# A change to a kernel

A Trainium2 kernel in raw Bass. Each change is traced through the code before it is run; then its result is given, and at the end why.

## The inputs

From the reference program:

~~~python
kernel_name = 'mk_adj_preln_d1_adj_r2_35d757'
~~~

The reference program's inputs, by name, type and shape:

~~~text
x: float32 [64, 128, 512]
adj: float32 [64, 128, 128]
L0_gnn_n2e_q_w: float32 [512, 512]
L0_gnn_n2e_q_b: float32 [512]
L0_gnn_n2e_k_w: float32 [512, 512]
L0_gnn_n2e_k_b: float32 [512]
L0_gnn_n2e_v_w: float32 [512, 512]
L0_gnn_n2e_v_b: float32 [512]
L0_gnn_e2n_q_w: float32 [512, 512]
L0_gnn_e2n_q_b: float32 [512]
L0_gnn_e2n_k_w: float32 [512, 512]
L0_gnn_e2n_k_b: float32 [512]
L0_gnn_e2n_v_w: float32 [512, 512]
L0_gnn_e2n_v_b: float32 [512]
L0_gnn_norm1_g: float32 [512]
L0_gnn_norm1_b: float32 [512]
L0_gnn_norm2_g: float32 [512]
L0_gnn_norm2_b: float32 [512]
L0_gnn_norm3_g: float32 [512]
L0_gnn_norm3_b: float32 [512]
L0_gnn_ffn_w1: float32 [2048, 512]
L0_gnn_ffn_b1: float32 [2048]
L0_gnn_ffn_w2: float32 [512, 2048]
L0_gnn_ffn_b2: float32 [512]
~~~

## The kernel

This version passes the check below. Parts that the changes do not touch are left out, as marked.

~~~python
from contextlib import ExitStack
import concourse.bass as bass
from concourse import mybir
F32 = mybir.dt.float32
F32R = mybir.dt.float32r
BF16 = mybir.dt.bfloat16
ALU = mybir.AluOpType
ACT = mybir.ActivationFunctionType
AX = mybir.AxisListType
P = 128
D = 512
KT = D // P
H = 8
HD = D // H
HU = H // 2
HV = HD + 1
GB = 4
R = GB * P
DF = 2048
FT = DF // P
LN_EPS = 1e-5
SCALE = HD ** -0.5
MASKED = -1e30
# ... lines 24 to 78 stand in the diff
            out.append(("load_h", 0, 1))
            if not last:
                out.extend([("load_x", 0), ("load_x", 1)])
        if v >= 2 and v % 2 == 0:
            nb = v // 2 + 1
            if nb < GB:
                out.append(("load_h", layer, nb))
            elif layer == 0:
                out.append(("load_h", 1, 0))
            elif not last:
                out.append(("load_h", 2, 0))
        if not last and layer == 1 and v in (2, 4, 6):
            out.append(("mask", 1, v // 2 - 1))
        if not last and u == 15:
            out.append(("keep_stats",))
# ... lines 94 to 129 stand in the diff
    eng.wait_ge(sem, value)
def wait_alone(eng, sem, value):
    if isinstance(value, int) and value <= 0:
        return
    eng.wait_ge(sem, value)
    eng.nop(nofuse=True)
def attention_pass(nc, x, adj, w, cols, rows_in, n2):
    ngroups = x.shape[0] // GB
    W_ORDER = ["q", "k", "v", "q2", "ek", "ev"]
    COL = {"q": 0, "k": 1, "q2": 2, "ek": 3, "g1": 4, "b1": 5}
    x_v = x.rearrange("(g b) p d -> g b p d", b=GB)
    n2_v = n2.rearrange("(g b) p d -> g b p d", b=GB)
    adj_v = adj.rearrange("(g b) i j -> g i b j", b=GB)
    def graph(view, g, b):
        if isinstance(g, int):
            return view[g, b]
        return view[bass.ds(g, 1), b].rearrange("o p d -> (o p) d")
    ctx = ExitStack()
    with ctx:
        def sb(name, shape, dt=F32):
            return ctx.enter_context(nc.sbuf_tensor(name, shape, dt))
        def sem(name):
            return ctx.enter_context(nc.semaphore(name))
        w_hi = {k: sb(f"w_{k}_hi", [P, KT, D], F32R) for k in W_ORDER}
        w_lo = {k: sb(f"w_{k}_lo", [P, KT, D], F32R) for k in W_ORDER}
        hT_hi, hT_lo = sb("hT_hi", [P, KT, R], F32R), sb("hT_lo", [P, KT, R], F32R)
        eT_hi, eT_lo = sb("eT_hi", [P, KT, R], F32R), sb("eT_lo", [P, KT, R], F32R)
        proj = {k: sb(f"proj_{k}", [P, KT, R]) for k in ("q", "k", "q2", "ek")}
# ... lines 158 to 166 stand in the diff
        mask = sb("mask", [P, GB, P], BF16)
        ident = sb("ident", [P, P])
        ident_b = sb("ident_b", [P, P], BF16)
# ... lines 170 to 179 stand in the diff
        ps_probT, ps_turn = bank[6], bank[7]
        s_const = sem("s_const")
        s_ident0, s_ident = sem("s_ident0"), sem("s_ident")
        s_ones = sem("s_ones")
        s_stage = [sem(f"s_stage{i}") for i in range(2)]
        s_matvec = sem("s_matvec")
# ... lines 186 to 193 left out
        s_scores, s_peak, s_shift, s_exp = sem("s_scores"), sem("s_peak"), sem("s_shift"), sem("s_exp")
        s_pt, s_pt_evac = sem("s_pt"), sem("s_pt_evac")
        s_av, s_recip, s_norm, s_add = sem("s_av"), sem("s_recip"), sem("s_norm"), sem("s_add")
        s_tile = sem("s_tile")
        s_evac = [sem(f"s_evac{i}") for i in range(2)]
        s_turn, s_turn_hi, s_turn_lo = sem("s_turn"), sem("s_turn_hi"), sem("s_turn_lo")
# ... lines 200 to 208 stand in the diff
        def parity_heads(ap, par):
            return ap.rearrange("p (j two d) -> p two j d", two=2, d=HD)[:, par]
        def run_groups(eng, body):
            body(0, True, False)
            with eng.Fori(1, ngroups - 1) as g:
                body(g, False, False)
            body(ngroups - 1, False, True)
        block = ctx.enter_context(nc.Block())
        @block.sync
        def _(sp):
            def load_x(g, b):
                sp.dma_start(x_row[b % 2][:, :], graph(x_v, g, b)).then_inc(s_xin[b % 2], 16)
            def load_h(g, b):
                sp.dma_start(h_row[b % 2][:, :], graph(x_v, g, b)).then_inc(s_hin[b % 2], 16)
            def load_adj(g):
# ... lines 224 to 230 stand in the diff
            for k, src in zip(("v", "ev"), rows_in):
                sp.dma_start(bias_row[k][:, :], src.partition_broadcast(P)).then_inc(s_const, 16)
            load_adj(0)
            stage = (proj["q2"], proj["ek"])
            for i, k in enumerate(W_ORDER):
                if i >= 2:
                    sp.wait_ge(s_wlo, i - 1)
                sp.dma_start(stage[i % 2][:, :, :], w[k].rearrange("(k p) n -> p k n", p=P)).then_inc(s_stage[i % 2], 16)
                if i < 2:
                    sp.wait_ge(s_turn, i + 1)
                    load_x(0, i + 2)
            load_h(0, 0)
            def body(g, first, last):
                for step in steps_of_group(first, last):
# ... lines 245 to 253 stand in the diff
                        unit = 8 * layer + 2 * b - 3
                        wait_alone(sp, s_add, g * UNITS + unit + 1 if not (first and unit < 0) else 0)
                        load_h(g + 1 if layer == 2 else g, b)
                    elif step[0] == "load_adj":
                        wait_alone(sp, s_mask, g * GB + GB)
                        load_adj(g + 1)
                    elif step[0] == "apply" and step[1] != 0:
                        gg, b = (g, step[2]) if step[1] == 1 else (g - 1, 3)
                        wait_alone(sp, s_apply, gg * 8 + 4 + b + 1)
                        store_n2(gg, b)
# ... lines 264 to 271 stand in the diff
            nc.gpsimd.memset(ident_b[:, :], 0.0).then_inc(s_ident0, 1)
            nc.gpsimd.memset(neg_half[:, :], -0.5).then_inc(s_ident0, 1)
            pool.wait_ge(s_ident0, 3)
            for m in (ident, ident_b):
                nc.gpsimd.affine_select(out=m[:, :], in_=m[:, :], compare_op=ALU.not_equal, fill=1.0,
                                        base=0, pattern=[[-1, P]], channel_multiplier=1).then_inc(s_ident, 1)
# ... lines 278 to 280 left out
            def norm_factors(n, mv, var, rstd, shift, s_mv, s_var, s_rstd, s_ln):
                wait_alone(pool, s_mv, n + 1)
                nc.gpsimd.tensor_scalar(var[:, :], mv[:, 1:2], LN_EPS, None, ALU.add).then_inc(s_var, 1)
                pool.wait_ge(s_var, n + 1)
                nc.gpsimd.tensor_tensor(rstd, var[:, :], neg_half[:, :], ALU.pow).then_inc(s_rstd, 1)
                wait_alone(pool, s_rstd, n + 1)
                nc.gpsimd.tensor_scalar(shift, mv[:, 0:1], rstd, -1.0, ALU.mult, ALU.mult).then_inc(s_ln, 1)
            def ln_x(n, b):
                norm_factors(n, mv_x[:, b % 2, :], var_x, ln_next[:, b, 0:1], ln_next[:, b, 1:2],
                             s_mv_x, s_var_x, s_rstd_x, s_ln_x)
# ... lines 291 to 297 stand in the diff
                ln_x(b, b)
            def body(g, first, last):
                for step in steps_of_group(first, last):
                    if step[0] == "mask":
                        b = step[2]
                        gg = g + step[1]
                        wait_alone(pool, s_scores, (gg - 1) * UNITS + 8 + 2 * b + 2)
                        make_mask(gg, b)
                    elif step[0] == "ln_x":
                        b = step[1]
                        wait_alone(pool, s_keep, g + 1)
                        ln_x(g * GB + (GB + b), b)
                    elif step[0] == "ln_row":
                        ln_rows(g * 8 + 4 * step[1] + step[2], step[2])
                    elif step[0] == "add_h":
                        u = step[1]
                        b, par = (u % 8) // 2, u % 2
# ... lines 315 to 326 stand in the diff
        def _(act):
            def relu_x(n, b):
                act.wait_ge(s_ln_x, n + 1)
                nc.scalar.activation(x_row[b % 2][:, :], x_row[b % 2][:, :], ACT.Relu, bias=ln_next[:, b, 1:2],
                                     scale=ln_next[:, b, 0:1]).then_inc(s_relu, 1)
            def turn_hi(no, kind, b):
                dst = hT_hi if kind == "h" else eT_hi
                wait(act, s_turn, no + 1)
                nc.scalar.activation(dst[:, :, b * P:(b + 1) * P], ps_turn[:, :].rearrange("p (k r) -> p k r", k=KT),
                                     ACT.Copy).then_inc(s_turn_hi, 1)
            def split_hi(i):
# ... lines 338 to 341 left out
                nc.scalar.activation(w_hi[W_ORDER[i]][:, :, :], (proj["q2"], proj["ek"])[i % 2][:, :, :],
                                     ACT.Copy).then_inc(s_whi, 1)
            def evac(no, t):
                kind, m = TILE_KIND[t]
                if kind in ("v", "ev"):
                    return
                wait(act, s_tile, no + 1)
                nc.scalar.activation(proj[kind][:, m, :], ps_tile[t % 2][:, :], ACT.Identity,
                                     bias=col[:, COL[kind], m:m + 1]).then_inc(s_evac[t % 2], 1)
            def keep():
# ... lines 352 to 359 stand in the diff
                turn_hi(b, "h", b)
                if b < 2:
                    split_hi(b)
            keep()
            split_hi(2)
            split_hi(3)
            for t in range(TILES - PRO_TILES, TILES):
                evac(t - PRO_TILES, t)
            split_hi(4)
# ... lines 369 to 375 stand in the diff
                        pt_evac(g * UNITS + step[1], step[1] % UNITS)
                    elif step[0] == "h_again":
                        layer, b = step[1:]
                        act.wait_ge(s_hin[b % 2], g * 64 + 16 * (2 * layer + b // 2 + 1))
                        act.wait_ge(s_keep, g + 1)
                        nc.scalar.activation(h_row[b % 2][:, :], h_row[b % 2][:, :], ACT.Relu, bias=ln_cur[:, b, 1:2],
                                             scale=ln_cur[:, b, 0:1]).then_inc(s_hagain, 1)
                    elif step[0] == "exp":
                        u = step[1]
                        act.wait_ge(s_shift, g * UNITS + u + 1)
                        nc.scalar.activation(prob[u % 2][:, :], prob[u % 2][:, :], ACT.Exp, scale=SCALE).then_inc(s_exp, 1)
                    elif step[0] == "evac":
                        evac(g * TILES + (PRO_TILES + step[1]), step[1])
                    elif step[0] == "apply":
                        apply(g * 8 + 4 * step[1] + step[2], step[2])
# ... lines 391 to 397 stand in the diff
            pt_evac(ngroups * UNITS - 1, UNITS - 1)
            apply(ngroups * 8 - 1, 3)
        @block.vector
        def _(dve):
# ... lines 402 to 418 stand in the diff
                nc.vector.tensor_tensor(lo[:, :, b * P:(b + 1) * P], ps_turn[:, :].rearrange("p (k r) -> p k r", k=KT),
                                        hi[:, :, b * P:(b + 1) * P].bitcast(F32), ALU.subtract).then_inc(s_turn_lo, 1)
            def split_lo(i):
                k = W_ORDER[i]
                stage = (proj["q2"], proj["ek"])[i % 2]
                if i >= 4:
                    dve.wait_ge(s_stage[i % 2], 16 * (i // 2 + 1))
                    dve.wait_ge(s_matvec, i - 3)
                    if k == "ek":
                        nc.vector.tensor_tensor(col[:, COL["ek"], :], ps_av[0][:, 0:KT], col[:, COL["ek"], :],
                                                ALU.add).then_inc(s_bias, 1)
                    else:
                        nc.vector.tensor_tensor(bias_row["ev"][:, :], ps_av[1][:, :], bias_row["ev"][:, :],
                                                ALU.add).then_inc(s_bias, 1)
                    for t in range(KT):
# ... lines 434 to 439 left out
            def evac(no, t):
                kind, b = TILE_KIND[t]
                if kind not in ("v", "ev"):
                    return
                wait(dve, s_tile, no + 1)
                nc.vector.tensor_tensor(val[kind][:, b, :, 0:HD], ps_tile[t % 2][:, :].rearrange("p (h d) -> p h d", h=H),
                                        bias_row[kind][:, :].rearrange("p (h d) -> p h d", h=H),
                                        ALU.add).then_inc(s_evac[t % 2], 1)
            dve.wait_ge(s_const, 48)
            for b in range(GB):
                ln_x(0, b, b)
                turn_lo(b, "h", b)
# ... lines 452 to 455 left out
            for t in range(TILES - PRO_TILES, TILES):
                evac(t - PRO_TILES, t)
            split_lo(4)
            split_lo(5)
            dve.wait_ge(s_bias, 2)
            def normalise(g, n, u):
                layer, b, par = (u % UNITS) // 8, (u % 8) // 2, u % 2
# ... lines 463 to 483 stand in the diff
                        n = g * UNITS + u
                        src = ps_scores[u % 2][:, :].rearrange("p (j k) -> p j k", j=HU)
                        dve.wait_ge(s_scores, n + 1)
                        nc.vector.tensor_reduce(peak[:, u % 2, :], src, AX.X, ALU.max).then_inc(s_peak, 1)
                        if not (first and u < 2):
                            dve.wait_ge(s_pt, n - 1)
                        dve.wait_ge(s_peak, n + 1)
                        nc.vector.tensor_tensor(prob[u % 2][:, :].rearrange("p (j k) -> p j k", j=HU), src,
                                                peak[:, u % 2, :].unsqueeze(2).broadcast_to([P, HU, P]),
# ... lines 493 to 495 left out
                    elif step[0] == "evac":
                        evac(g * TILES + (PRO_TILES + step[1]), step[1])
                    elif step[0] == "ln_row":
                        layer, b = step[1:]
                        ln_rows(g * 8 + 4 * layer + b, b, g * UNITS + 8 * layer + 2 * b + 1)
# ... lines 501 to 507 stand in the diff
        @block.tensor
        def _(pe):
            def turn(no, src, ready, count):
                wait(pe, ready, count)
                wait(pe, s_turn_lo, no)
                for k in range(KT):
                    last = nc.tensor.transpose(ps_turn[:, k * P:(k + 1) * P], src[:, k * P:(k + 1) * P], ident[:, :])
                last.then_inc(s_turn, 1)
            def half_tile(g, t, part):
                kind, m = TILE_KIND[t]
                hi, lo = (eT_hi, eT_lo) if kind in ("ek", "ev") else (hT_hi, hT_lo)
                if part == 0:
                    wait(pe, s_evac[t % 2], g * (TILES // 2) + (PRO_TILES // 2 + t // 2))
                for k in range(2 * part, 2 * part + 2):
                    for a, c in (("hi", "hi"), ("hi", "lo"), ("lo", "hi")):
                        if kind in ("v", "ev"):
                            lhsT = (hi if a == "hi" else lo)[:, k, m * P:(m + 1) * P]
                            rhs = (w_hi if c == "hi" else w_lo)[kind][:, k, :]
                        else:
                            lhsT = (w_hi if a == "hi" else w_lo)[kind][:, k, m * P:(m + 1) * P]
                            rhs = (hi if c == "hi" else lo)[:, k, :]
                        last = nc.tensor.matmul(ps_tile[t % 2][:, :], lhsT, rhs, start=(k == 0 and a + c == "hihi"),
                                                stop=(k == KT - 1 and a == "lo"))
# ... lines 531 to 533 left out
            for b in range(GB):
                turn(b, x_row[b % 2], s_relu, b + 1)
            pe.wait_ge(s_turn_lo, GB)
            for t in range(TILES - PRO_TILES, TILES):
                pe.wait_ge(s_wlo, {"q": 1, "k": 2, "v": 3}[TILE_KIND[t][0]])
# ... lines 539 to 541 left out
            for m in range(KT):
                for k in range(KT):
                    last = nc.tensor.matmul(ps_av[0][:, m:m + 1], proj["q2"][:, k, m * P:(m + 1) * P],
                                            col[:, COL["b1"], k:k + 1], start=(k == 0), stop=(k == KT - 1))
            last.then_inc(s_matvec, 1)
            pe.wait_ge(s_stage[1], 48)
            for k in range(KT):
                last = nc.tensor.matmul(ps_av[1][:, :], col[:, COL["b1"], k:k + 1].broadcast_to([P, P]),
                                        proj["ek"][:, k, :], start=(k == 0), stop=(k == KT - 1))
# ... lines 551 to 554 left out
            def transpose_probs(n, u):
                pe.wait_ge(s_exp, n + 1)
                wait(pe, s_pt_evac, n)
                for j in range(HU):
                    last = nc.tensor.transpose(ps_probT[:, j * P:(j + 1) * P], prob[u % 2][:, j * P:(j + 1) * P], ident[:, :])
                last.then_inc(s_pt, 1)
            def attend(g, n, u):
                layer, b, par = (u % UNITS) // 8, (u % 8) // 2, u % 2
                pe.wait_ge(s_pt_evac, n + 1)
                wait(pe, s_norm, n - 1)
                if layer == 0 and u % UNITS < 2:
                    wait_tile(pe, g - 1, TILE_OF[("v", 2)])
                    wait_tile(pe, g - 1, TILE_OF[("v", 3)])
# ... lines 568 to 574 stand in the diff
                for step in steps_of_group(first, last):
                    if step[0] == "scores":
                        u = step[1]
                        layer, b, par = u // 8, (u % 8) // 2, u % 2
                        n = g * UNITS + u
                        if not (first and u < 2):
                            pe.wait_ge(s_shift, n - 1)
                        if layer == 0 and par == 0:
                            pe.wait_ge(s_mask, g * GB + (b + 1))
                        if layer == 0 and u == 0:
                            wait_tile(pe, g - 1, TILE_OF[("q", 3)])
                            wait_tile(pe, g - 1, TILE_OF[("k", 3)])
                        if layer == 1 and u == 8:
                            wait_tile(pe, g, TILE_OF[("ek", 3)])
                            wait_tile(pe, g, TILE_OF[("ek", 2)])
                        every = (lambda ap: ap.unsqueeze(1).broadcast_to([P, HU, P]))
                        out = ps_scores[u % 2]
                        if layer == 0:
# ... lines 593 to 595 left out
                        q, k = (proj["q"], proj["k"]) if layer == 0 else (proj["q2"], proj["ek"])
                        half = slice(HD * par, HD * (par + 1))
                        for j in range(HU):
                            mm = nc.tensor.matmul(out[:, j * P:(j + 1) * P], q[half, j, b * P:(b + 1) * P],
                                                  k[half, j, b * P:(b + 1) * P], start=False, stop=(j == HU - 1))
                        mm.then_inc(s_scores, 1)
                    elif step[0] == "pt":
                        transpose_probs(g * UNITS + step[1], step[1] % UNITS)
                    elif step[0] == "av":
                        attend(g, g * UNITS + step[1], step[1] % UNITS)
                    elif step[0] == "half":
                        t, part = step[1:]
# ... lines 608 to 621 stand in the diff
def ffn_steps(g_first, g_last, prep):
    out = []
    for t in range(FT):
        out.extend([("up", t), ("gelu", t)])
        if prep and t + 2 < FT:
            out.extend([("prep", t + 2)])
        if t or not g_first:
            out.append(("down", t - 1))
        out.append(("split", t))
        if t == 0 and not g_first:
            out.extend([("add_res", mt) for mt in range(GB)])
        if t in (2, 3) and not g_first:
            out.append(("load_x", -1, t))
        if 1 <= t <= GB and not g_first:
            out.extend([("finish", t - 1)])
        if 5 <= t < 5 + GB and not g_last and not g_first:
            out.append(("load_n2", t - 5))
        if t in (9, 10):
            out.append(("load_x", 0, t - 9))
        if t == FT - 2 and g_first and not g_last:
            out.extend([("load_n2", b) for b in range(GB)])
        if not g_last:
            at = (8, 10, 12, 14) if not g_first else (15, 15, 15, 15)
            out.extend([("turn", b) for b in range(GB) if at[b] == t])
    return out
def ffn_pass(nc, n2, x, w1, w2, cols, rows_in, out):
    cols_n, cols_b = cols
    ngroups = x.shape[0] // GB
    x_v = x.rearrange("(g b) p d -> g b p d", b=GB)
    n2_v = n2.rearrange("(g b) p d -> g b p d", b=GB)
# ... lines 652 to 654 left out
    def graph(view, g, b):
        if isinstance(g, int):
            return view[g, b]
        return view[bass.ds(g, 1), b].rearrange("o p d -> (o p) d")
    ctx = ExitStack()
    with ctx:
        def sb(name, shape, dt=F32):
            return ctx.enter_context(nc.sbuf_tensor(name, shape, dt))
        def sem(name):
            return ctx.enter_context(nc.semaphore(name))
        w1_hi, w1_lo = sb("w1_hi", [P, KT, DF], F32R), sb("w1_lo", [P, KT, DF], F32R)
        w2_hi, w2_lo = sb("w2_hi", [P, FT, D], F32R), sb("w2_lo", [P, FT, D], F32R)
        nT_hi = [sb(f"nT_hi{i}", [P, KT, R], F32R) for i in range(2)]
        nT_lo = [sb(f"nT_lo{i}", [P, KT, R], F32R) for i in range(2)]
        n_row = [sb(f"n_row{i}", [P, GB, D]) for i in range(2)]
        x_res = [sb(f"x_res{i}", [P, D]) for i in range(2)]
# ... lines 671 to 673 left out
        gain2, shift2 = sb("gain2", [P, D]), sb("shift2", [P, D])
        gain3, shift3 = sb("gain3", [P, D]), sb("shift3", [P, D])
        bias_down = act_f[1]
        col = sb("fcol", [P, 2, KT])
# ... lines 678 to 680 left out
        st = sb("fst", [P, 2, 6])
        mv = sb("fmv", [P, 2, 2])
        var = sb("fvar", [P, 1])
        ln = sb("fln", [P, 2, 2])
        bank = [ctx.enter_context(nc.psum_tensor(f"fbank{i}", [P, 512], F32)) for i in range(8)]
# ... lines 686 to 695 left out
        s_turn, s_turn_hi, s_turn_lo = sem("f_turn"), sem("f_turn_hi"), sem("f_turn_lo")
# ... lines 697 to 700 left out
        s_bn, s_mv, s_var, s_rstd, s_ln = (sem(f"f_{n}") for n in ("bn", "mv", "var", "rstd", "ln"))
        s_apply, s_gain3, s_xb, s_out = sem("f_apply"), sem("f_gain3"), sem("f_xb"), sem("f_out")
        s_store = [sem(f"f_store{b}") for b in range(GB)]
        stage1 = [n_row[1][:, 2 * i, :].rearrange("p (k n) -> p k n", k=KT) for i in range(2)]
        stage2 = [n_row[1][:, 2 * i + 1, :] for i in range(2)]
        def run_pairs(eng, body):
            body(0, 0, True, False)
            body(1, 1, False, False)
            with eng.Fori(1, ngroups // 2 - 1) as pair:
                body(pair * 2, 0, False, False)
                body(pair * 2 + 1, 1, False, False)
            body(ngroups - 2, 0, False, False)
            body(ngroups - 1, 1, False, True)
        block = ctx.enter_context(nc.Block())
        @block.sync
        def _(sp):
            def load_n2(g, par, b):
                sp.dma_start(n_row[par][:, b, :], graph(n2_v, g, b)).then_inc(s_n2in[b], 16)
            def load_x(g, b):
                sp.dma_start(x_res[b % 2][:, :], graph(x_v, g, b)).then_inc(s_xin[b % 2], 16)
            def load_weights(t):
                if t >= 2:
                    sp.wait_ge(s_wlo, 2 * (t - 1))
                sp.dma_start(stage1[t % 2], w1_v[t]).then_inc(s_w1in[t % 2], 16)
                sp.dma_start(stage2[t % 2], w2_v[t]).then_inc(s_w2in[t % 2], 16)
            def store(g, par, b):
                wait_alone(sp, s_out, g * GB + (b + 1))
                sp.dma_start(graph(out_v, g, b), n_row[par][:, b, :]).then_inc(s_store[b], 16)
            for b in range(GB):
                load_n2(0, 0, b)
                if b == 0:
                    sp.dma_start(col[:, :, :], cols_n).then_inc(s_const, 16)
                    sp.dma_start(bias_up[:, :], cols_b).then_inc(s_const, 16)
                    load_weights(0)
                    load_weights(1)
            for dst, src in zip((gain2[:, :], shift2[:, :], bias_down[:, :], gain3[:, :], shift3[:, :]), rows_in):
                sp.dma_start(dst, src.partition_broadcast(P)).then_inc(s_const, 16)
            def body(g, par, first, last):
                for step in ffn_steps(first, last, first):
                    if step[0] == "prep":
                        load_weights(step[1])
                    elif step[0] == "load_n2":
                        b = step[1]
                        if first:
                            sp.wait_ge(s_wlo, 2 * FT)
                        else:
                            wait_alone(sp, s_store[b], g * 16)
                        load_n2(g + 1, 1 - par, b)
                    elif step[0] == "load_x":
                        gg, b = g + step[1], step[2]
                        wait_alone(sp, s_out, gg * GB + (b - 1))
# ... lines 752 to 759 left out
            for b in range(GB):
                sp.wait_ge(s_store[b], 16 * ngroups)
        @block.gpsimd
        def _(pool):
# ... lines 764 to 771 left out
            def residual(n, par, b):
                pool.wait_ge(s_turn, n + 1)
# ... lines 774 to 776 left out
            def finish(g, par, b):
                n = g * GB + b
                wait_alone(pool, s_mv, n + 1)
                nc.gpsimd.tensor_scalar(var[:, :], mv[:, b % 2, 1:2], LN_EPS, None, ALU.add).then_inc(s_var, 1)
                pool.wait_ge(s_var, n + 1)
                if not (isinstance(g, int) and n < 2):
                    pool.wait_ge(s_apply, n - 1)
# ... lines 784 to 789 left out
                pool.wait_ge(s_apply, n + 1)
# ... lines 791 to 806 left out
        def _(act):
            def turn_hi(n, par, b):
                act.wait_ge(s_turn, n + 1)
                nc.scalar.activation(nT_hi[par][:, :, b * P:(b + 1) * P], ps_turn[:, :].rearrange("p (k r) -> p k r", k=KT),
                                     ACT.Copy).then_inc(s_turn_hi, 1)
            def prep_hi(t):
                act.wait_ge(s_fold, t + 1)
                nc.scalar.activation(w1_hi[:, :, t * P:(t + 1) * P], stage1[t % 2], ACT.Copy).then_inc(s_whi, 1)
                act.wait_ge(s_w2in[t % 2], 16 * (t // 2 + 1))
                nc.scalar.activation(w2_hi[:, t, :], stage2[t % 2], ACT.Copy).then_inc(s_whi, 1)
            def apply(n, par, b):
                act.wait_ge(s_ln, n + 1)
                nc.scalar.activation(n_row[par][:, b, :], n_row[par][:, b, :], ACT.Identity, bias=ln[:, b % 2, 1:2],
                                     scale=ln[:, b % 2, 0:1]).then_inc(s_apply, 1)
# ... lines 821 to 825 left out
            def body(g, par, first, last):
                for step in ffn_steps(first, last, first):
                    if step[0] == "gelu":
# ... lines 829 to 837 left out
                        nc.scalar.activation(act_f[t % 2][:, :], ps_up[t % 2][:, :], ACT.Gelu,
                                             bias=bias_up[:, t:t + 1]).then_inc(s_gelu, 1)
# ... lines 840 to 849 left out
        def _(dve):
            def turn_lo(n, par, b):
                dve.wait_ge(s_turn_hi, n + 1)
                nc.vector.tensor_tensor(nT_lo[par][:, :, b * P:(b + 1) * P], ps_turn[:, :].rearrange("p (k r) -> p k r", k=KT),
                                        nT_hi[par][:, :, b * P:(b + 1) * P].bitcast(F32), ALU.subtract).then_inc(s_turn_lo, 1)
# ... lines 855 to 865 left out
            def stats(g, n, par, b):
                if not (isinstance(n, int) and n < 2):
                    dve.wait_ge(s_ln, n - 1)
                dve.wait_ge(s_sum, n + 1)
                nc.vector.bn_stats(st[:, b % 2, :], n_row[par][:, b, :]).then_inc(s_bn, 1)
                wait_alone(dve, s_bn, n + 1)
                nc.vector.bn_aggr(mv[:, b % 2, :], st[:, b % 2, :]).then_inc(s_mv, 1)
# ... lines 873 to 908 left out
        def _(pe):
            def turn(n, g, par, b):
                pe.wait_ge(s_n2in[b], g * 16 + 16)
                wait(pe, s_turn_lo, n)
                for k in range(KT):
                    last = nc.tensor.transpose(ps_turn[:, k * P:(k + 1) * P], n_row[par][:, b, k * P:(k + 1) * P], ident[:, :])
                last.then_inc(s_turn, 1)
            def prep(t):
                pe.wait_ge(s_w1in[t % 2], 16 * (t // 2 + 1))
                wait(pe, s_bias, t)
# ... lines 919 to 940 left out
            def body(g, par, first, last):
                for step in ffn_steps(first, last, first):
                    if step[0] == "up":
# ... lines 944 to 947 left out
                        if t == 0:
                            pe.wait_ge(s_turn_lo, g * GB + GB)
# ... lines 950 to 967 left out
def kernel(**inputs):
# ... lines 969 to 992 left out
    n2 = nc.dram_tensor("n2_scratch", shape, _mybir.dt.float32, kind="Internal").ap()
# ... lines 994 to 1000 left out
~~~

## The check

Each version is built for the chip and then run in the instruction-level simulator with its race detector on. The run must end, and the outputs must be finite and agree with the reference within bounds. A version can fail by a data race, a semaphore race, a deadlock, NaN or inf, wrong values, a read of memory that it has not written, or a refusal by the build. The simulator fills memory that was never written with NaN and refuses most reads of bytes that still belong to an earlier tile.

## Change 1, to the kernel above

~~~diff
--- before.py
+++ after.py
@@ -24,55 +24,58 @@
 UNITS = 4 * GB
 TILES = 24
 PRO_TILES = 12
-TILE_KIND = ([("q2", m) for m in range(KT)] + [("ev", 0), ("ev", 1), ("ev", 2)]
+TILE_KIND = ([("q2", 0), ("q2", 1), ("q2", 2), ("ev", 0), ("q2", 3), ("ev", 1), ("ev", 2)]
              + [("ek", m) for m in range(KT)] + [("ev", 3)]
              + [(w, m) for m in range(KT) for w in ("q", "k")] + [("v", b) for b in range(GB)])
 TILE_OF = {k: t for t, k in enumerate(TILE_KIND)}
+HALVES_L0 = (1, 1, 1, 1, 1, 1, 2, 1)
+HALVES_L1 = (3,) * 8
 TRANSPOSES = 8
 def steps_of_group(first, last):
-    halves = [("half", t, s) for t in range(TILES) for s in range(2)]
     out = []
-    def tile(kind, idx, parts=(0, 1)):
-        for s in parts:
-            out.append(("half", TILE_OF[(kind, idx)], s))
-            if s == 1:
-                out.append(("evac", TILE_OF[(kind, idx)]))
+    def halves(lo, hi):
+        for n in range(lo, hi):
+            out.append(("half", n // 2, n % 2))
+            if n % 2 == 1:
+                out.append(("evac", n // 2))
+    def tile(kind, idx):
+        t = TILE_OF[(kind, idx)]
+        halves(2 * t, 2 * t + 2)
     def finish(u):
         out.extend([("pt", u), ("pt_evac", u)])
     def values(u):
         out.extend([("av", u), ("norm", u), ("add_h", u)])
     for u in range(UNITS):
         layer, v = divmod(u, 8)
-        b = v // 2
         out.extend([("scores", u), ("shift", u)])
         prev = u - 1 if u else -1
         has_prev = u not in (0, 8) or (u == 0 and not first)
+        if v % 2 == 0:
+            b = v // 2 - 2
+            if b >= 0:
+                out.append(("apply", layer, b))
+            elif layer == 0 and not first:
+                out.append(("apply", -1, b + 4))
+            out.append(("h_again", layer, v // 2))
+        if not last and u in (5, 7):
+            out.append(("relu_x", (u - 5) // 2))
         if has_prev:
             finish(prev)
-        if v % 2 == 0:
-            out.append(("h_again", layer, b))
         out.append(("exp", u))
+        if v in (3, 5, 7):
+            out.append(("ln_row", layer, (v - 3) // 2))
+        if u == 1 and not first:
+            out.append(("ln_row", -1, 3))
         if u == 0 and not first:
             out.append(("mask", 0, 3))
-        if u == 1:
-            if not first:
-                out.extend([("ln_row", -1, 3), ("apply", -1, 3)])
-            if not last:
-                out.append(("load_adj",))
-        if v in (3, 5, 7):
-            out.extend([("ln_row", layer, (v - 3) // 2), ("apply", layer, (v - 3) // 2)])
+        if u == 1 and not last:
+            out.append(("load_adj",))
         if not last and u in (4, 6):
-            out.extend([("ln_x", (u - 4) // 2), ("relu_x", (u - 4) // 2)])
+            out.append(("ln_x", (u - 4) // 2))
         if layer == 0:
-            for h in halves[u:u + 1]:
-                out.append(h)
-                if h[2] == 1:
-                    out.append(("evac", h[1]))
+            halves(sum(HALVES_L0[:v]), sum(HALVES_L0[:v + 1]))
         elif not last:
-            for h in halves[24 + 3 * v:27 + 3 * v]:
-                out.append(h)
-                if h[2] == 1:
-                    out.append(("evac", h[1]))
+            halves(24 + sum(HALVES_L1[:v]), 24 + sum(HALVES_L1[:v + 1]))
         if has_prev:
             values(prev)
         if u == 0:
@@ -94,36 +97,25 @@
         if layer == 0 and v in (4, 6):
             out.extend([("t_edge", v // 2 - 2), ("t_evac", "edge", v // 2 - 2)])
         if u == 7:
+            out.append(("apply", 0, 2))
             finish(7)
-            tile("ev", 0, (0,))
+            halves(9, 10)
             values(7)
             out.append(("load_h", 1, 1))
-            out.append(("ln_row", 0, 3))
-            tile("ev", 0, (1,))
-            out.extend([("t_edge", 2), ("t_evac", "edge", 2)])
+            out.extend([("t_edge", 2), ("t_evac", "edge", 2), ("ln_row", 0, 3)])
             tile("ev", 1)
             out.append(("apply", 0, 3))
-            if not last:
-                out.extend([("t_h", 0), ("t_evac", "h", 0), ("load_x", 2)])
-            tile("ev", 2, (0,))
+            halves(12, 13)
             out.extend([("t_edge", 3), ("t_evac", "edge", 3)])
-            tile("ev", 2, (1,))
-            tile("ek", 0)
-            if not last:
-                out.extend([("t_h", 1), ("t_evac", "h", 1), ("load_x", 3), ("ln_x", 2), ("relu_x", 2)])
-            tile("ek", 1)
-            tile("ek", 2)
-            if not last:
-                out.extend([("t_h", 2), ("t_evac", "h", 2), ("ln_x", 3), ("relu_x", 3)])
-            tile("ek", 3)
-            if not last:
-                out.extend([("t_h", 3), ("t_evac", "h", 3)])
+            halves(13, 14)
+            for m in range(KT):
+                tile("ek", m)
+                if not last:
+                    out.extend([("t_h", m), ("t_evac", "h", m)])
+                    if m < 2:
+                        out.extend([("load_x", m + 2), ("ln_x", m + 2), ("relu_x", m + 2)])
             tile("ev", 3)
     return out
-def transpose_index(kind, b, last):
-    if last:
-        return b
-    return {"edge": (0, 1, 2, 4), "h": (3, 5, 6, 7)}[kind][b]
 def wait(eng, sem, value):
     if isinstance(value, int) and value <= 0:
         return
@@ -158,9 +150,9 @@
         val = {k: sb(f"val_{k}", [P, GB, H, HV]) for k in ("v", "ev")}
         h_row = [sb(f"h_row{i}", [P, D]) for i in range(2)]
         x_row = [sb(f"x_row{i}", [P, D]) for i in range(2)]
-        row = [sb(f"row{i}", [P, D]) for i in range(2)]
+        row = [sb(f"row{i}", [P, D]) for i in range(GB)]
         prob = [sb(f"prob{i}", [P, HU * P]) for i in range(2)]
-        probT = [sb(f"probT{i}", [P, HU * P]) for i in range(2)]
+        probT = sb("probT", [P, HU * P])
         bias_row = {"v": sb("bias_v", [P, D]), "ev": sb("bias_ev", [P, D])}
         col = sb("col", [P, 6, KT])
         adj_in = sb("adj_in", [P, GB, P])
@@ -170,10 +162,10 @@
         neg_half = sb("neg_half", [P, 1])
         peak = sb("peak", [P, 2, HU])
         recip = sb("recip", [P, 2, HU])
-        st_row, st_x = sb("st_row", [P, 6]), sb("st_x", [P, 6])
-        mv_row, mv_x = sb("mv_row", [P, 2, 2]), sb("mv_x", [P, 2, 2])
+        st_row, st_x = sb("st_row", [P, GB, 6]), sb("st_x", [P, 2, 6])
+        mv_row, mv_x = sb("mv_row", [P, GB, 2]), sb("mv_x", [P, 2, 2])
         var_row, var_x = sb("var_row", [P, 1]), sb("var_x", [P, 1])
-        ln_row = sb("ln_row", [P, 2, 2])
+        ln_row = sb("ln_row", [P, GB, 2])
         ln_next, ln_cur = sb("ln_next", [P, GB, 2]), sb("ln_cur", [P, GB, 2])
         bank = [ctx.enter_context(nc.psum_tensor(f"bank{i}", [P, 512], F32)) for i in range(8)]
         ps_scores, ps_tile, ps_av = bank[0:2], bank[2:4], bank[4:6]
@@ -200,9 +192,9 @@
         s_bn_row, s_mv_row, s_var_row, s_rstd_row, s_ln_row = (sem(f"s_{n}_row") for n in ("bn", "mv", "var", "rstd", "ln"))
         s_bn_x, s_mv_x, s_var_x, s_rstd_x, s_ln_x = (sem(f"s_{n}_x") for n in ("bn", "mv", "var", "rstd", "ln"))
         s_apply, s_relu, s_keep = sem("s_apply"), sem("s_relu"), sem("s_keep")
-        s_store = [sem(f"s_store{i}") for i in range(2)]
-        def turn_no(g, kind, b, last):
-            return GB + TRANSPOSES * g + transpose_index(kind, b, last)
+        s_store = [sem(f"s_store{i}") for i in range(GB)]
+        def turn_no(g, kind, b):
+            return GB + TRANSPOSES * g + {"edge": 0, "h": GB}[kind] + b
         def wait_tile(eng, g, t):
             wait(eng, s_evac[t % 2], (PRO_TILES + TILES * g) // 2 + t // 2 + 1 if isinstance(g, int)
                  else g * (TILES // 2) + (PRO_TILES // 2 + t // 2 + 1))
@@ -224,7 +216,7 @@
                 src = adj_v[g] if isinstance(g, int) else adj_v[bass.ds(g, 1)].rearrange("o i b j -> (o i) b j")
                 sp.dma_start(adj_in[:, :, :], src).then_inc(s_adj, 16)
             def store_n2(g, b):
-                sp.dma_start(graph(n2_v, g, b), row[b % 2][:, :]).then_inc(s_store[b % 2], 16)
+                sp.dma_start(graph(n2_v, g, b), row[b][:, :]).then_inc(s_store[b], 16)
             load_x(0, 0)
             load_x(0, 1)
             sp.dma_start(col[:, :, :], cols).then_inc(s_const, 16)
@@ -245,9 +237,9 @@
                     if step[0] == "load_x":
                         b = step[1]
                         if b < 2:
-                            wait_alone(sp, s_turn, 4 if first else turn_no(g - 1, "h", b + 2, False) + 1)
+                            wait_alone(sp, s_turn, 4 if first else turn_no(g - 1, "h", b + 2) + 1)
                         else:
-                            wait_alone(sp, s_turn, turn_no(g, "h", b - 2, False) + 1)
+                            wait_alone(sp, s_turn, turn_no(g, "h", b - 2) + 1)
                         load_x(g + 1, b)
                     elif step[0] == "load_h":
                         layer, b = step[1:]
@@ -264,8 +256,8 @@
             run_groups(sp, body)
             sp.wait_ge(s_apply, 8 * ngroups)
             store_n2(ngroups - 1, 3)
-            for i in range(2):
-                sp.wait_ge(s_store[i], 16 * 2 * ngroups)
+            for b in range(GB):
+                sp.wait_ge(s_store[b], 16 * ngroups)
         @block.gpsimd
         def _(pool):
             nc.gpsimd.memset(ident[:, :], 0.0).then_inc(s_ident0, 1)
@@ -291,7 +283,7 @@
             def ln_rows(n, b):
                 if not (isinstance(n, int) and n < 2):
                     wait_alone(pool, s_apply, n - 1)
-                norm_factors(n, mv_row[:, b % 2, :], var_row, ln_row[:, b % 2, 0:1], ln_row[:, b % 2, 1:2],
+                norm_factors(n, mv_row[:, b, :], var_row, ln_row[:, b, 0:1], ln_row[:, b, 1:2],
                              s_mv_row, s_var_row, s_rstd_row, s_ln_row)
             for b in range(GB):
                 make_mask(0, b)
@@ -315,12 +307,12 @@
                         n = g * UNITS + u
                         pool.wait_ge(s_norm, n + 1)
                         pool.wait_ge(s_hagain, g * 8 + u // 2 + 1)
-                        out = parity_heads(row[b % 2][:, :], par)
+                        out = parity_heads(row[b][:, :], par)
                         nc.gpsimd.tensor_tensor(out, out, parity_heads(h_row[b % 2][:, :], par), ALU.add).then_inc(s_add, 1)
             run_groups(pool, body)
             n = ngroups * UNITS - 1
             pool.wait_ge(s_norm, n + 1)
-            out = parity_heads(row[1][:, :], 1)
+            out = parity_heads(row[3][:, :], 1)
             nc.gpsimd.tensor_tensor(out, out, parity_heads(h_row[1][:, :], 1), ALU.add).then_inc(s_add, 1)
             ln_rows(ngroups * 8 - 1, 3)
         @block.scalar
@@ -352,8 +344,8 @@
                 nc.scalar.activation(ln_cur[:, :, :], ln_next[:, :, :], ACT.Copy).then_inc(s_keep, 1)
             def apply(n, b):
                 act.wait_ge(s_ln_row, n + 1)
-                nc.scalar.activation(row[b % 2][:, :], row[b % 2][:, :], ACT.Identity, bias=ln_row[:, b % 2, 1:2],
-                                     scale=ln_row[:, b % 2, 0:1]).then_inc(s_apply, 1)
+                nc.scalar.activation(row[b][:, :], row[b][:, :], ACT.Identity, bias=ln_row[:, b, 1:2],
+                                     scale=ln_row[:, b, 0:1]).then_inc(s_apply, 1)
             act.wait_ge(s_const, 48)
             for b in range(GB):
                 relu_x(b, b)
@@ -369,7 +361,7 @@
             split_hi(5)
             def pt_evac(n, u):
                 act.wait_ge(s_pt, n + 1)
-                nc.scalar.activation(probT[u % 2][:, :], ps_probT[:, :], ACT.Copy).then_inc(s_pt_evac, 1)
+                nc.scalar.activation(probT[:, :], ps_probT[:, :], ACT.Copy).then_inc(s_pt_evac, 1)
             def body(g, first, last):
                 for step in steps_of_group(first, last):
                     if step[0] == "pt_evac":
@@ -391,7 +383,7 @@
                     elif step[0] == "relu_x":
                         relu_x(g * GB + (GB + step[1]), step[1])
                     elif step[0] == "t_evac":
-                        turn_hi(turn_no(g, step[1], step[2], last), step[1], step[2])
+                        turn_hi(turn_no(g, step[1], step[2]), step[1], step[2])
                     elif step[0] == "keep_stats":
                         keep()
             run_groups(act, body)
@@ -402,17 +394,17 @@
             for k in ("v", "ev"):
                 last_ones = nc.vector.memset(val[k][:, :, :, HD:HV], 1.0).then_inc(s_ones, 1)
             def stats(n, src, st, mv, s_bn, s_mv):
-                nc.vector.bn_stats(st[:, :], src).then_inc(s_bn, 1)
+                nc.vector.bn_stats(st, src).then_inc(s_bn, 1)
                 wait_alone(dve, s_bn, n + 1)
-                nc.vector.bn_aggr(mv, st[:, :]).then_inc(s_mv, 1)
+                nc.vector.bn_aggr(mv, st).then_inc(s_mv, 1)
             def ln_x(g, n, b):
                 dve.wait_ge(s_xin[b % 2], g * 32 + 16 * (b // 2 + 1))
                 if not (isinstance(n, int) and n < 2):
                     dve.wait_ge(s_ln_x, n - 1)
-                stats(n, x_row[b % 2][:, :], st_x, mv_x[:, b % 2, :], s_bn_x, s_mv_x)
+                stats(n, x_row[b % 2][:, :], st_x[:, b % 2, :], mv_x[:, b % 2, :], s_bn_x, s_mv_x)
             def ln_rows(n, b, unit_no):
                 dve.wait_ge(s_add, unit_no + 1)
-                stats(n, row[b % 2][:, :], st_row, mv_row[:, b % 2, :], s_bn_row, s_mv_row)
+                stats(n, row[b][:, :], st_row[:, b, :], mv_row[:, b, :], s_bn_row, s_mv_row)
             def turn_lo(no, kind, b):
                 hi, lo = (hT_hi, hT_lo) if kind == "h" else (eT_hi, eT_lo)
                 dve.wait_ge(s_turn_hi, no + 1)
@@ -463,21 +455,14 @@
                 dve.wait_ge(s_av, n + 1)
                 src = ps_av[par][:, 0:HU * HV].rearrange("p (j d) -> p j d", d=HV)
                 nc.vector.reciprocal(recip[:, par, :], src[:, :, HD]).then_inc(s_recip, 1)
-                if par == 0:
-                    if layer == 0 and b >= 2:
-                        dve.wait_ge(s_turn, turn_no(g, "edge", b - 2, u_last[0]) + 1)
-                    elif layer == 0:
-                        wait(dve, s_store[b % 2], g * 32)
-                    elif b < 2:
-                        dve.wait_ge(s_turn, turn_no(g, "edge", b + 2, u_last[0]) + 1)
-                    else:
-                        dve.wait_ge(s_store[b % 2], g * 32 + 16)
+                if par == 0 and layer == 0:
+                    wait(dve, s_store[b], g * 16)
+                elif par == 0:
+                    dve.wait_ge(s_turn, turn_no(g, "edge", b) + 1)
                 dve.wait_ge(s_recip, n + 1)
-                nc.vector.tensor_tensor(parity_heads(row[b % 2][:, :], par), src[:, :, 0:HD],
+                nc.vector.tensor_tensor(parity_heads(row[b][:, :], par), src[:, :, 0:HD],
                                         recip[:, par, :].unsqueeze(2).broadcast_to([P, HU, HD]), ALU.mult).then_inc(s_norm, 1)
-            u_last = [False]
             def body(g, first, last):
-                u_last[0] = last
                 for step in steps_of_group(first, last):
                     if step[0] == "shift":
                         u = step[1]
@@ -501,7 +486,7 @@
                     elif step[0] == "ln_x":
                         ln_x(g + 1, g * GB + (GB + step[1]), step[1])
                     elif step[0] == "t_evac":
-                        turn_lo(turn_no(g, step[1], step[2], last), step[1], step[2])
+                        turn_lo(turn_no(g, step[1], step[2]), step[1], step[2])
             run_groups(dve, body)
             normalise(ngroups, ngroups * UNITS - 1, -1)
             ln_rows(ngroups * 8 - 1, 3, ngroups * UNITS - 1)
@@ -568,7 +553,7 @@
                 elif layer == 1 and par == 0:
                     wait_tile(pe, g, TILE_OF[("ev", b)])
                 for j in range(HU):
-                    last = nc.tensor.matmul(ps_av[par][:, j * HV:(j + 1) * HV], probT[u % 2][:, j * P:(j + 1) * P],
+                    last = nc.tensor.matmul(ps_av[par][:, j * HV:(j + 1) * HV], probT[:, j * P:(j + 1) * P],
                                             val[("v", "ev")[layer]][:, b, 2 * j + par, :], start=True, stop=True)
                 last.then_inc(s_av, 1)
             def body(g, first, last):
@@ -608,14 +593,14 @@
                         if part == 0 and TILE_KIND[t][0] in ("ev", "ek", "q"):
                             kind, m = TILE_KIND[t]
                             turned = ("edge", m) if kind == "ev" else ("edge", 3) if kind == "ek" else ("h", 3)
-                            pe.wait_ge(s_turn_lo, turn_no(g, *turned, last) + 1)
+                            pe.wait_ge(s_turn_lo, turn_no(g, *turned) + 1)
                         half_tile(g, t, part)
                     elif step[0] == "t_edge":
                         b = step[1]
-                        turn(turn_no(g, "edge", b, last), row[b % 2], s_apply, g * 8 + (b + 1))
+                        turn(turn_no(g, "edge", b), row[b], s_apply, g * 8 + (b + 1))
                     elif step[0] == "t_h":
                         b = step[1]
-                        turn(turn_no(g, "h", b, last), x_row[b % 2], s_relu, g * GB + (GB + b + 1))
+                        turn(turn_no(g, "h", b), x_row[b % 2], s_relu, g * GB + (GB + b + 1))
             run_groups(pe, body)
             transpose_probs(ngroups * UNITS - 1, UNITS - 1)
             attend(ngroups - 1, ngroups * UNITS - 1, UNITS - 1)
~~~

### Trace

1. Hunks in order.
 - Tile table and step generator: `TILE_KIND` reordered; `HALVES_L0/L1` set the halves per unit; `apply`, `h_again`, `relu_x`, `ln_row` move; the u == 7 tail is rewritten; `transpose_index` goes.
 - Buffers: `row` grows from 2 to `GB`; `probT` shrinks to one; `st_row`, `mv_row`, `ln_row` are indexed by b; `st_x` gets two slots.
 - Semaphores: `s_store` becomes four; `turn_no` becomes GB + 8g + {edge 0, h 4} + b.
 - SP: `store_n2` uses `row[b]` and `s_store[b]`; `load_x` waits take the new `turn_no`; final waits are 16 * ngroups per b.
 - Pool: `ln_rows`, `add_h` and the tail use b.
 - ACT: `apply`, `pt_evac` and `t_evac` are re-indexed.
 - DVE: `stats`, `ln_x`, `ln_rows` are re-indexed; `normalise` waits on `s_store[b]` or the edge turn.
 - PE: `attend` reads the single `probT`; turns are renumbered.

2. Does one `probT` let `pt_evac(n)` overwrite what `attend(n-1)` reads? PE order is pt(n-1), av(n-1), pt(n). At u = 7, values(6) precede finish(7), and unit 8 has `has_prev` false. ACT waits `s_pt` >= n+1, set by the last transpose of n. The Trainium skill states that matmuls start and complete in program order, so av(n-1) has finished. Reading the new data is held by `pe.wait_ge(s_pt_evac, n + 1)`.

3. Tile order. The prefix sums of `HALVES_L0` are 1,2,3,4,5,6,8,9. Halves 6 and 7 (tile 3, ev 0) fall in u = 6; t_edge 0 comes in u = 4. Half 8 is in u = 7, then half 9 ends tile 4 (q2 3). Tiles 5 and 6 (ev 1, ev 2) straddle t_edge 3: half 12 (ev 2) needs edge 2, which was turned just before ev 1. Tiles 7 to 10 are ek and 11 is ev 3. Layer 1 takes halves 24 to 47, three per unit. All 48 halves occur once, in order, so the parity counts of `s_evac` match.

4. Turn numbers. PE issues edge 0 (u = 4), edge 1 (u = 6), edges 2 and 3, then h 0 to 3. With `turn_no` these are 4+8g up to 11+8g, ascending. ACT and DVE follow the same list, so the counts agree.

5. `mv_row[b]`, `ln_row[b]` reuse. The next stats on b follow a `normalise` that waits on turn(edge b) in layer 1 or `s_store[b]` in layer 0. Each of those comes after apply, which waited on `s_ln_row`, so Pool's reads are ordered, provided the stores happen.

6. Apply list. With `b = v // 2 - 2`: u = 0 gives (-1,2), u = 2 gives (-1,3), both when not first; u = 4 gives (0,0), u = 6 gives (0,1), u = 7 gives (0,2) and later (0,3). Layer 1: u = 8 and 10 give nothing, u = 12 gives (1,0), u = 14 gives (1,1). Thus (1,2) and (1,3) are left for the next group. ACT computes n = 8g - 4 + 2 for (-1,2), which is the right number.

7. How does SP take ("apply", -1, 2)? The handler is outside every hunk: `gg, b = (g, step[2]) if step[1] == 1 else (g - 1, 3)`. So (-1,2) becomes store (g-1, 3), and (-1,3) becomes store (g-1, 3) again. Layer 1 itself yields only b = 0 and 1. The tail is `store_n2(ngroups - 1, 3)`. No call passes b = 2, so `s_store[2]` stays 0 for ever.

8. Who waits on it? DVE, `if par == 0 and layer == 0: wait(dve, s_store[b], g * 16)`. In group 0 the value is 0 and is skipped. In group 1, unit 4 (b = 2, par 0), emitted in u = 5, it needs 16. It is never met. DVE stops; `s_norm` does not advance; Pool's add_h(4) stops at `pool.wait_ge(s_norm, n + 1)`, and PE follows. This is certain on every schedule.

9. Does SP stop earlier? In group 1, u = 0, it waits `s_apply` >= 8. ACT's eighth apply is (-1,3) at u = 2. Pool's `ln_row(-1,3)` at u = 1 needs `s_apply` >= 6 and add_h of unit 15; neither needs SP work queued behind the wait, since `load_h(0,1)` serves h_again at u = 2, after that apply on ACT. SP therefore moves on.

10. The doubled store. Both SP calls in group 1 wait for `s_apply` 8 and write `n2[0,3]` from `row[3]`. Between them SP waits on `s_add` and `s_turn`, not on `s_store[3]`. The skill says two DMAs through the same engine are not ordered, so this is a write-write overlap in DRAM with equal bytes. It arises shortly before the DVE stall, and could be reported as a data race if the detector counts DMAs of one queue as unordered.

11. Tail. In the last group (1,2) is never emitted, and ACT's printed tail has only `apply(ngroups * 8 - 1, 3)`. `s_apply` would end at 8 * ngroups - 1, while SP does `sp.wait_ge(s_apply, 8 * ngroups)`. That is a second hang, and `sp.wait_ge(s_store[b], 16 * ngroups)` for b = 2 is a third.

12. Other places. `relu_x` at u = 5 and 7 follows `ln_x` at u = 4 and 6. `load_x(2)` waits for the h 0 turn. Apply (0,2) at u = 7 needs `ln_row(0,2)`, emitted earlier in the same unit on add_h(5). No cycle shows there. The added row slots are small (two of 2 KiB, one given back by `probT`).

13. Weighing. The missing store of b = 2 blocks DVE in group 1 with certainty, and the tail hangs independently. The doubled store is a possible earlier data-race report, depending on how same-queue writes are judged. The forecast is a hang.

Verdict before the run: it deadlocks (chance of passing: 3 in 100).

### Result

The version failed with a data race.

~~~text
RaceCondition: Single-core race (core 0)
WRITE(n2_scratch) without proper synchronization with prior op WRITE(n2_scratch) that updates s_store3 to 16, but this WRITE only waited on s_store3 >= 0. Both are SDMA packets (numbered per (queue, engine) ring, over the whole run, in the order their producers registered them): prior is packets on HWDGE queue of SP (qSPDynamicHW) engines 0,1,2,3,4,5,6,7,8,9,10,11,12,13,14,15 (#30 on engine 0); current is packets on HWDGE queue of SP (qSPDynamicHW) engines 0,1,2,3,4,5,6,7,8,9,10,11,12,13,14,15 (#35 on engine 0): same ring (engine 0), but no packet from #30 up to (not including) #35 carries DMB [cut]
Prior Instruction I-135 :  SP DMACopy out=[dt.float32@n2_scratch_set:R[SP_tmp_133][[512, 128], [1, 512]], R64[SP_bcreg1_lo:SP_bcreg1_hi]] in=[dt.float32@row3_set:[[512, 128], [1, 512]], R64[SP_bcreg1_lo:SP_bcreg1_hi]] queue=qSPDynamicHW mode=Copy oob_is_err=True cce_op=AluOpType.bypass single_packet=False ant_dge_precooked=True  update:S[s_store3]+=16
Current Instruction I-180 :  SP DMACopy out=[dt.float32@n2_scratch_set:R[SP_tmp_133][[512, 128], [1, 512]], R64[SP_bcreg1_lo:SP_bcreg1_hi]] in=[dt.float32@row3_set:[[512, 128], [1, 512]], R64[SP_bcreg1_lo:SP_bcreg1_hi]] queue=qSPDynamicHW mode=Copy oob_is_err=True cce_op=AluOpType.bypass single_packet=False ant_dge_precooked=True  update:S[s_store3]+=16
~~~

## Trying a fix

Steps 7 and 10 found it: `I-135` and `I-180`, packets #30 and #35, both store `row3` into `n2[g - 1, 3]` under `s_store3`, the second having waited only for 0. The message is cut. Repair needs the step's own b, plus step 11's missing apply and store of row 2.

~~~diff
--- before.py
+++ after.py
@@ -251,9 +251,10 @@
                         load_adj(g + 1)
                     elif step[0] == "apply" and step[1] != 0:
-                        gg, b = (g, step[2]) if step[1] == 1 else (g - 1, 3)
+                        gg, b = (g, step[2]) if step[1] == 1 else (g - 1, step[2])
                         wait_alone(sp, s_apply, gg * 8 + 4 + b + 1)
                         store_n2(gg, b)
             run_groups(sp, body)
             sp.wait_ge(s_apply, 8 * ngroups)
+            store_n2(ngroups - 1, 2)
             store_n2(ngroups - 1, 3)
             for b in range(GB):
@@ -389,4 +390,5 @@
             run_groups(act, body)
             pt_evac(ngroups * UNITS - 1, UNITS - 1)
+            apply(ngroups * 8 - 2, 2)
             apply(ngroups * 8 - 1, 3)
         @block.vector
~~~

Every group now stores each of its four rows once, so no two writes share a block of `n2` and `s_store[b]` ends at 16 * ngroups. `s_apply` ends at 8 * ngroups, and Pool's last `ln_rows` needs only 8 * ngroups - 2, reached before the tail. No buffer grows. The remaining risk is a fault in later groups that the early stop hid; the ring of waits shows none, so a pass is expected. Chance of passing: 90 in 100.

The patched version passed the check.

The run confirms that the decode and the two tail additions together pass; it tests none of them alone, and the patched version was not run on a chip. The patch cures the fault: each row's store now happens once per group, with no added wait between stores. Nothing of the change is undone. In the tail, the store of row 2 waits for both last applies, though it needs only the first of them.

## Why change 1 failed

The rule: a second DMA write to the same bytes must be ordered after the first one's completion, which a wait on its semaphore gives, directly or through another engine; by the Trainium skill, sharing an engine or queue does not order two DMAs. Before the change the only layer -1 step had b = 3, so the hard-coded 3 was right.

Equal bytes mean the pair itself would hardly damage data on a chip, but the same misdecode leaves DVE's wait unmet, so by the code a chip would hang (not run).

The trace in hindsight. Steps 7 and 10 found the fault; the error is in the ranking of step 13 and the verdict. Step 10 called it something that "could be reported as a data race if the detector counts DMAs of one queue as unordered", and step 13 put the hang first because it was certain.

Yet step 10 had itself quoted the rule that the same engine does not order DMAs, and had noted that no `s_store[3]` wait stood between the two stores. It also had the order, "shortly before the DVE stall", and a recount agrees: the second store comes at u = 2, while DVE's unmet wait belongs to unit 4, emitted in u = 5. SP's second store depends on nothing behind that wait, so the race comes first.

Step 10 also left out the `s_mask` wait of `load_adj` between the stores; it does not order them either.

The hangs of steps 8 and 11 follow from the printed code, but no run reached them. The patched version has neither: `step[2]` lets `s_store[2]` rise, the SP tail stores b = 2 and 3, and ACT gains `apply(ngroups * 8 - 2, 2)`.

To carry over. When a step generator starts to emit a new index, check every engine's decoder for hard-coded indices. Two DMA writes to one destination on one queue, with nothing that orders the second after the first one's completion, count as a race even when their bytes are equal, so rank that by when it is met against any later hang.
